# A change to a kernel

A Trainium2 kernel in raw Bass. Each change is traced through the code before it is run; then its result is given, and at the end why.

## The inputs

From the reference program:

~~~python
kernel_name = 'mk_hybrid_d1_jaxref_r4_32e7fc'
~~~

The reference program's inputs, by name, type and shape:

~~~text
L0_attn_a_x: float32 [4, 512, 512]
L0_attn_a_w_in: float32 [6144, 512]
L0_attn_a_w_out: float32 [512, 2048]
L0_attn_b_Wqa: float32 [512, 384]
L0_attn_b_Wqb: float32 [384, 2048]
L0_attn_b_Wkva: float32 [512, 192]
L0_attn_b_Wkvb: float32 [128, 3072]
L0_attn_b_Wo: float32 [2048, 512]
L0_ffn_gate_w: float32 [512, 8]
L0_ffn_w1: float32 [8, 512, 256]
L0_ffn_b1: float32 [8, 256]
L0_ffn_w2: float32 [8, 256, 512]
L0_ffn_b2: float32 [8, 512]
L0_ffn_shared_w1: float32 [512, 512]
L0_ffn_shared_b1: float32 [512]
L0_ffn_shared_w2: float32 [512, 512]
L0_ffn_shared_b2: float32 [512]
~~~

## The kernel

This version passes the check below. Parts that the changes do not touch are left out, as marked.

~~~python
from contextlib import ExitStack
import numpy as np
import concourse.bass as bass
from concourse import mybir
F32 = mybir.dt.float32
F32R = mybir.dt.float32r
ALU = mybir.AluOpType
ACT = mybir.ActivationFunctionType
AX = mybir.AxisListType
P = 128
D = 512
KD = D // P
B = 4
S = 512
NT = S // P
H = 16
DH = 128
HALF = 64
QUARTER = 32
KQ = 3
E = 8
NE = E + 2
HF = 256
KH = HF // P
# ... lines 25 to 28 left out
HI, LO = 0, 1
# ... lines 30 to 33 left out
S_AT = [0, 128, 384, 768]
S_COLS = 1280
def product(nc, out, hi, lo, mov_hi, mov_lo, first, last):
    nc.tensor.matmul(out, hi, mov_hi, start=first, stop=False)
    nc.tensor.matmul(out, hi, mov_lo, start=False, stop=False)
    return nc.tensor.matmul(out, lo, mov_hi, start=False, stop=last)
def constants(nc, pool, m):
    nc.gpsimd.memset(m.ident[:, :], 0.0).then_inc(m.const_set, 1)
    nc.gpsimd.memset(m.mask[:, :], 0.0).then_inc(m.const_set, 1)
    nc.gpsimd.memset(m.pt_hi[:, PT_ZERO:PT_ZERO + P].bitcast(F32), 0.0).then_inc(m.const_set, 1)
    nc.gpsimd.memset(m.pt_lo[:, PT_ZERO:PT_ZERO + P].bitcast(F32), 0.0).then_inc(m.const_set, 1)
# ... lines 45 to 58 stand in the diff
    c = B * r + b
    for t in range(NT):
        if tile_loaded:
# ... lines 62 to 89 left out
def norm_tile_vector(nc, dve, m, n, r, b, t):
# ... lines 91 to 93 left out
    at = (slice(None), b, slice(None), slice(t * P, t * P + P))
    nc.vector.tensor_tensor(m.xT[LO][at], norm_bank(m, r, t)[:, :].rearrange("p (k n) -> p k n", k=KD),
                            m.xT[HI][at].bitcast(F32), ALU.subtract).then_inc(n.xt_lo, 1)
# ... lines 97 to 99 left out
def norm_tile_scalar(nc, act, m, n, r, b, t):
    act.wait_ge(n.turned, NT * (B * r + b) + t + 1)
    nc.scalar.activation(m.xT[HI][:, b, :, t * P:t * P + P],
                         norm_bank(m, r, t)[:, :].rearrange("p (k n) -> p k n", k=KD),
                         ACT.Copy).then_inc(n.xt_hi, 1)
def norm_tile_tensor(nc, pe, m, n, r, b, t):
# ... lines 106 to 109 left out
    for k in range(KD):
        last = nc.tensor.transpose(norm_bank(m, r, t)[:, k * P:k * P + P],
                                   m.xn[:, t % 2, k * P:k * P + P], m.ident[:, :])
    last.then_inc(n.turned, 1)
OPEN = -1
def nothing(*_):
    pass
# ... lines 117 to 124 stand in the diff
        pe.wait_ge(a.q_lo, u + 1)
        pe.wait_ge(a.k_lo, u + 1)
        k_hi, k_lo = keys(b)
        for t in range(NT):
            out, n = scores_of(m, t)
            at = slice(t * P, t * P + P)
            product(nc, out, m.q[HI][:, at], m.q[LO][:, at], k_hi[:, 0:n], k_lo[:, 0:n],
                    True, True).then_inc(a.scores_done, 1)
    def turn(u):
        pe.wait_ge(a.probs_ready, NT * (u + 1))
        for group in ((0,), (1,), (3, 2)):
            col = 0
            for j in group:
                for t in range(j, NT):
                    last = nc.tensor.transpose(m.bank[min(j, 2)][:, col:col + P],
# ... lines 140 to 153 stand in the diff
        if tiles[0] == 0:
            pe.wait_ge(a.o_lo, v + 1)
        for t in tiles:
            ge(pe, a.y_added, NT * v + t - 1)
# ... lines 158 to 164 stand in the diff
            ge(pe, a.nope_out, s)
# ... lines 166 to 183 stand in the diff
        else:
            for k in range(KD):
                at = slice(512 + k * DH, 512 + k * DH + DH)
# ... lines 187 to 217 stand in the diff
            scores(u, bu)
# ... lines 219 to 262 stand in the diff
        act.wait_ge(a.w_loaded, 16 * h + 16)
        if again:
            act.wait_ge(a.proj_done, proj * B * h - (1 if mla else 0))
        else:
            free(0)
    if mla and part == 1 and again:
        act.wait_ge(a.proj_done, proj * B * h)
    src, dst = parts[part]
    if mla and part == 2:
        act.wait_ge(a.wo_loaded, 16 * h + 16)
        if again:
            act.wait_ge(a.combined, h)
        nc.scalar.activation(m.w[HI][:, dst[0]:dst[1]], m.wo_raw[:, 0:D], ACT.Copy).then_inc(a.w_hi, 1)
# ... lines 276 to 296 stand in the diff
            at = m.s[:, S_AT[t]:S_AT[t] + (t + 1) * P]
            nc.scalar.activation(at, at, ACT.Exp, bias=m.top[:, b, t:t + 1], scale=-1.0,
                                 accum_out=m.rowsum[:, b, t:t + 1]).then_inc(a.probs_ready, 1)
    def probs_hi(u):
# ... lines 301 to 307 stand in the diff
        ahead = mla and new and b == B - 1 and not last_head(h)
        if fresh:
            split_w(h, 0, n1)
        if n1:
# ... lines 312 to 318 stand in the diff
            if mla:
                nc.scalar.activation(m.qf[0:HALF, :], m.bank[3][0:HALF, :], ACT.Copy).then_inc(a.nope_out, 1)
                if ahead:
                    split_w(h + 1, 0, True)
            else:
                nc.scalar.activation(m.q[HI][:, :], m.bank[3][:, :], ACT.Copy).then_inc(a.q_hi, 1)
# ... lines 325 to 327 left out
        if new:
            act.wait_ge(a.proj_done, proj * s + 2)
            if mla:
                nc.scalar.activation(m.xT[HI][0:HALF, b, KQ, :], m.bank[4][0:HALF, :], ACT.Copy).then_inc(a.k_hi, 1)
                if b == 0:
                    act.wait_ge(a.combined, h + 1)
                    if n1:
                        act.wait_ge(a.y_done, 16 * h - 8)
# ... lines 336 to 339 left out
                nc.scalar.activation(m.q[HI][:, :], m.qf[:, :], ACT.Copy).then_inc(a.q_hi, 1)
                if b == 0:
                    nc.scalar.activation(m.wo[HI][:, one(h % 2), :], m.bank[3][:, :].rearrange("p (a n) -> p a n", a=1),
                                         ACT.Copy).then_inc(a.wo_hi, 1)
                if ahead:
                    split_w(h + 1, 1, True)
                    split_w(h + 1, 2, True)
                if mid:
# ... lines 348 to 358 stand in the diff
            ge(act, a.y_done, 4 * u)
            nc.scalar.activation(m.o[HI][:, :], m.bank[5][:, :], ACT.Copy).then_inc(a.o_hi, 1)
        if mid and not new:
# ... lines 362 to 383 stand in the diff
            n = (t + 1) * P
            nc.vector.tensor_tensor_reduce(
                out=m.s[:, S_AT[t]:S_AT[t] + n], in0=out[:, 0:n], in1=m.mask[:, S - n:S], scale=-SCALE,
                scalar=FLT_MAX, op0=ALU.add, op1=ALU.min, accum_out=m.top[:, b, t:t + 1]).then_inc(a.masked, 1)
    def add_output(v, b, tiles):
        for t in tiles:
            dve.wait_ge(a.y_done, NT * v + t + 1)
# ... lines 391 to 393 left out
    def probs_lo(u):
        for g, (dst, n, src) in enumerate(((0, 512, 0), (512, 384, 1), (1024, 384, 2))):
            dve.wait_ge(a.pt_hi, 3 * u + g + 1)
            nc.vector.tensor_tensor(m.pt_lo[:, dst:dst + n], m.bank[src][:, 0:n],
# ... lines 398 to 404 stand in the diff
            dve.wait_ge(a.scores_done, NT * (u + 1))
        if n2:
            nc.vector.reciprocal(m.inv[:, bv, :], m.rowsum[:, bv, :]).then_inc(a.inverted, 1)
        if n1:
            mask_and_max(u, bu)
        if new and mla:
            dve.wait_ge(a.proj_done, proj * s + 1)
# ... lines 412 to 423 left out
        if new:
            dve.wait_ge(a.k_hi, s + 1)
            if mla:
                rest(m.xT[LO][0:HALF, b, KQ, :], m.bank[4][0:HALF, :], m.xT[HI][0:HALF, b, KQ, :], a.k_lo)
                if b == 0:
                    dve.wait_ge(a.wo_hi, h + 1)
# ... lines 430 to 434 left out
            if mid:
                mid()
            hook(b, 2)
        if n2:
            add_output(v, bv, (2, 3))
        if n1:
            dve.wait_ge(a.o_hi, u + 1)
# ... lines 442 to 468 stand in the diff
    nc.gpsimd.tensor_tensor(m.w[LO][:, at], raw[:, src[0]:src[1]], m.w[HI][:, at].bitcast(F32),
                            ALU.subtract).then_inc(a.w_lo, 1)
# ... lines 471 to 486 stand in the diff
            pool.wait_ge(a.rope_out, s + 1)
            ge(pool, a.q_lo, s)
            ge(pool, a.v_lo, s)
            if b == 0:
                pool.wait_ge(a.w_lo, 3 * (h + 1))
            nc.gpsimd.tensor_tensor(m.qf[HALF:P, :], m.ra[HALF:P, :], m.rb[HALF:P, :],
                                    ALU.add).then_inc(a.rope_added, 1)
            ahead = b == B - 1 and not last_head(h)
            if ahead:
                pool.wait_ge(a.rope_added, s + 1)
                rest_w(h + 1, 0)
            pool.wait_ge(a.q_hi, s + 1)
            nc.gpsimd.tensor_tensor(m.q[LO][:, :], m.qf[:, :], m.q[HI][:, :].bitcast(F32),
                                    ALU.subtract).then_inc(a.q_lo, 1)
            if ahead:
                rest_w(h + 1, 1)
                rest_w(h + 1, 2)
# ... lines 504 to 523 stand in the diff
    return slice(i, i + 1) if isinstance(i, int) else bass.ds(i, 1)
def ge(eng, sem, value):
    if not isinstance(value, int) or value > 0:
        eng.wait_ge(sem, value)
# ... lines 528 to 532 left out
LATENT_BANK = [0, 1, 2, 5, 6]
def latent_tensor(nc, pe, m, l, f, input_ready, first):
    for b in range(B):
        input_ready(b)
        for c in range(KQ + 2):
            if b == 0 and c == 0:
                pe.wait_ge(l.w_lo, 1)
            if b == 0 and c == KQ - 1:
                pe.wait_ge(f.y_added, NT * B * NE)
            if b == 0 and c == KQ:
                pe.wait_ge(l.w_lo, 2)
            if b:
                if c <= KQ:
                    pe.wait_ge(l.lo, (KQ + 1) * (b - 1) + c + 1)
                else:
                    pe.wait_ge(l.rope_out, b)
            for k in range(KD):
                at = slice(k * 384 + c * P, k * 384 + c * P + P) if c < KQ else \
                    slice(k * 192 + HALF * (c - KQ), k * 192 + HALF * (c - KQ) + P)
                w = m.w if c < KQ else m.wo1
                last = product(nc, m.bank[LATENT_BANK[c]][:, :], w[HI][:, at], w[LO][:, at],
# ... lines 554 to 559 left out
        for t in range(NT):
            last = nc.tensor.transpose(m.bank[7][:, t * P:t * P + P], m.ckv32[:, t * P:t * P + P], m.ident[:, :])
# ... lines 562 to 586 left out
def latent_vector(nc, dve, m, l, first):
# ... lines 588 to 591 left out
    for b in range(B):
# ... lines 593 to 596 left out
        for c in range(KQ + 1):
            dve.wait_ge(l.hi, (KQ + 1) * b + c + 1)
            lo, hi = (m.xT[LO][:, b, c, :], m.xT[HI][:, b, c, :]) if c < KQ else (m.ckv[LO][:, b, :], m.ckv[HI][:, b, :])
# ... lines 600 to 604 left out
    for p, (lo, hi, raw, n) in enumerate(((m.w[LO], m.w[HI], m.w_raw, 1536), (m.wo1[LO], m.wo1[HI], m.wo_raw, 768))):
# ... lines 606 to 625 left out
GROUP = 32
BIAS_ROWS = 3 * GROUP
def gate_vector(nc, dve, m, g, b):
# ... lines 629 to 655 left out
    then(nc.vector.tensor_tensor(m.pick2[:, :, :], m.pick2[:, :, :], wide(m.top2), ALU.mult))
    then(nc.vector.tensor_tensor(m.gates[:, b * NT:(b + 1) * NT, 2:NE], m.pick1[:, :, :], m.pick2[:, :, :], ALU.add))
# ... lines 658 to 663 stand in the diff
    then(nc.vector.tensor_tensor(lo, gates, hi.bitcast(F32), ALU.subtract))
    assert count[0] == CHAIN * (b + 1)
Y_BANK = [2, 5, 6, 7]
W1_PARTS = [slice(0, KD * HF // 2), slice(KD * HF // 2, KD * HF)]
def expert_tensor(nc, pe, m, f, g, input_ready, first=nothing, after=nothing):
    def up(s, e, b, hook=nothing):
        for j in range(KH):
            ge(pe, f.gelu_done, KH * s - KH + j + 1)
            for k in range(KD):
                if b == 0 and j == 0 and k % (KD // 2) == 0:
                    pe.wait_ge(f.w1_lo, 2 * e + 1 + k // (KD // 2))
                at = slice(k * HF + j * P, k * HF + j * P + P)
                last = product(nc, m.bank[j][:, :], m.w[HI][:, at], m.w[LO][:, at],
                               m.xT[HI][:, b, k, :], m.xT[LO][:, b, k, :], k == 0, k == KD - 1)
            last.then_inc(f.up_done, 1)
            hook(j)
    def down(u, half, hook=nothing, biases=None):
# ... lines 681 to 683 left out
        for t in range(NT):
            ge(pe, f.y_added, NT * u - NT + t + 1)
            for k in range(KH):
                at = slice(t * P, t * P + P)
                last = product(nc, m.bank[Y_BANK[t]][:, :], m.h[HI][:, half, k, at], m.h[LO][:, half, k, at],
                               m.wo[HI][:, k, :], m.wo[LO][:, k, :], k == 0, k == KH - 1 and biases is None)
            if biases is not None:
                last = nc.tensor.matmul(m.bank[Y_BANK[t]][:, :], m.gt[:, t * P:t * P + P], m.b2[:, :],
# ... lines 692 to 694 left out
    def logits(b):
# ... lines 696 to 699 left out
        for k in range(KD):
            for part in (HI, LO):
                last = nc.tensor.matmul(m.bank[3][0:2 * E, :], m.gw[:, k, :], m.xT[part][:, b, k, :],
                                        start=k == 0 and part == HI, stop=k == KD - 1 and part == LO)
        last.then_inc(g.lt_done, 1)
    def turn_logits(b):
        pe.wait_ge(g.lt_out, b + 1)
        ge(pe, g.gt_out, b)
        for t in range(NT):
            last = nc.tensor.transpose(m.bank[4][:, t * 2 * E:t * 2 * E + 2 * E], m.lt[:, t * P:t * P + P],
                                       m.ident[0:2 * E, 0:2 * E])
        last.then_inc(g.logits_done, 1)
    def turn_gates(b):
        pe.wait_ge(g.chain, CHAIN * (b + 1))
        for t in range(NT):
            last = nc.tensor.transpose(m.bank[4][0:BIAS_ROWS, t * P:t * P + P], m.packed[:, t, :].bitcast(F32),
                                       m.ident[:, :])
        last.then_inc(g.gt_done, 1)
    def step(e, b, biases=None):
        s = B * e + b
        up(s, e, b, hook=lambda j: turn_gates(biases) if biases is not None and j == 0 else None)
        if b == 1:
            pe.wait_ge(f.w2_lo, e + 1)
        down(s - 1, (b - 1) % 2, biases=biases)
    for b in range(B):
        input_ready(b)
        up(b, 0, b, hook=lambda j: first(b, j))
# ... lines 727 to 736 left out
        up(s, 1, b, hook=lambda j: turn_gates(b - 1) if b and j == 0 else None)
# ... lines 738 to 742 left out
        step(2, b, biases=None if b else B - 1)
# ... lines 744 to 753 left out
    for at in W1_PARTS:
        nc.scalar.activation(m.w[HI][:, at], m.w_raw[:, at], ACT.Copy).then_inc(f.w1_hi, 1)
    nc.scalar.activation(m.bias[:, :], m.b1[:, one(e), :], ACT.Copy).then_inc(f.bias_set, 1)
def expert_scalar(nc, act, m, f, g, a, first=nothing, mid=nothing, after=nothing):
    def step(e, b, n1, logits=False, gates=None, hook=nothing):
        s = B * e + b
        hook(b, OPEN)
        if b == 0 and n1:
            act.wait_ge(f.up_done, KH * s)
            split_w1(nc, act, m, f, e)
        if logits:
            act.wait_ge(g.lt_done, b + 1)
            nc.scalar.activation(m.lt[:, :], m.bank[3][0:2 * E, :], ACT.Copy).then_inc(g.lt_out, 1)
        act.wait_ge(f.bias_set, e + 1)
        for j in range(KH):
            act.wait_ge(f.up_done, KH * s + j + 1)
            ge(act, f.h_lo, KH * s - KH + j + 1)
            nc.scalar.activation(m.hid[:, j, :], m.bank[j][:, :], ACT.Gelu,
                                 bias=m.bias[:, j:j + 1]).then_inc(f.gelu_done, 1)
            act.wait_ge(f.gelu_done, KH * s + j + 1)
            if j == 0 and not (isinstance(e, int) and s < 2):
                act.wait_ge(f.y_done, NT * (s - 1))
            nc.scalar.activation(m.h[HI][:, b % 2, j, :], m.hid[:, j, :], ACT.Copy).then_inc(f.h_hi, 1)
            if j == 0 and gates is not None:
                act.wait_ge(g.gt_done, gates + 1)
                nc.scalar.activation(m.gt[:, :], m.bank[4][0:BIAS_ROWS, :], ACT.Copy).then_inc(g.gt_out, 1)
            hook(b, j)
        hook(b, 2)
        hook(b, 3)
        if b == 0:
            act.wait_ge(f.w2_loaded, 16 * e + 16)
            if n1:
                act.wait_ge(f.y_done, NT * s)
            else:
                act.wait_ge(a.y_done, NT * B * H)
            nc.scalar.activation(m.wo[HI][:, :, :], m.wo_raw[:, :].rearrange("p (k n) -> p k n", k=KH), ACT.Copy).then_inc(f.w2_hi, 1)
        if logits:
            act.wait_ge(g.chain, CHAIN * b + GAP)
            nc.scalar.activation(m.gap_exp[:, :], m.gap[:, :], ACT.Exp).then_inc(g.exp_done, 1)
    for b in range(B):
        step(0, b, False, hook=first)
    for b in range(B):
        step(1, b, True, logits=True, gates=b - 1 if b else None)
    for b in range(B):
        step(2, b, True, gates=None if b else B - 1)
# ... lines 799 to 805 left out
def expert_vector(nc, dve, m, f, g, first=nothing, mid=nothing, after=nothing):
# ... lines 807 to 812 left out
    def step(e, b, n1, gates=False, hook=nothing):
        s = B * e + b
        hook(b, OPEN)
        for j in range(KH):
            dve.wait_ge(f.h_hi, KH * s + j + 1)
            nc.vector.tensor_tensor(m.h[LO][:, b % 2, j, :], m.hid[:, j, :], m.h[HI][:, b % 2, j, :].bitcast(F32),
                                    ALU.subtract).then_inc(f.h_lo, 1)
            hook(b, j)
        if gates:
            gate_vector(nc, dve, m, g, b)
        if n1:
            add(s - 1, (b - 1) % B, e if b else e - 1, (0, 1))
        hook(b, 2)
        if n1:
            add(s - 1, (b - 1) % B, e if b else e - 1, (2, 3))
        hook(b, 3)
# ... lines 829 to 831 left out
        step(1, b, True, gates=True)
# ... lines 833 to 844 left out
def expert_gpsimd(nc, pool, m, f):
    def expert(e):
        for part, at in enumerate(W1_PARTS):
            pool.wait_ge(f.w1_hi, 2 * e + part + 1)
            nc.gpsimd.tensor_tensor(m.w[LO][:, at], m.w_raw[:, at], m.w[HI][:, at].bitcast(F32),
                                    ALU.subtract).then_inc(f.w1_lo, 1)
        pool.wait_ge(f.w2_hi, e + 1)
        nc.gpsimd.tensor_tensor(m.wo[LO][:, :, :], m.wo_raw[:, :].rearrange("p (k n) -> p k n", k=KH),
                                m.wo[HI][:, :, :].bitcast(F32), ALU.subtract).then_inc(f.w2_lo, 1)
    expert(0)
    with pool.Fori(1, NE) as e:
        expert(e)
# ... lines 857 to 863 stand in the diff
        sp.dma_start(m.w_raw[:, 0:KD * HF], w1[one(e), :, :].rearrange("e p n -> p (e n)")).then_inc(f.w1_loaded, 16)
        if not first:
            sp.wait_ge(f.w2_lo, e)
        sp.dma_start(m.wo_raw[:, :], w2[one(e), :, :].rearrange("e p n -> p (e n)")).then_inc(f.w2_loaded, 16)
    expert(0, True)
    with sp.Fori(1, NE) as e:
# ... lines 870 to 881 left out
class AttendSems:
    def __init__(self, sem, mla):
        self.w_loaded = sem("w_loaded")
        self.wo_loaded = sem("wo_loaded")
        self.w_hi = sem("w_hi")
        self.w_lo = sem("w_lo")
        self.wo_hi = sem("wo_hi")
        self.wo_lo = sem("wo_lo")
        self.proj_done = sem("proj_done")
        self.q_hi = sem("q_hi")
        self.q_lo = sem("q_lo")
        self.k_hi = sem("k_hi")
        self.k_lo = sem("k_lo")
        self.v_hi = sem("v_hi")
        self.v_lo = sem("v_lo")
# ... lines 897 to 903 left out
        self.av_done = sem("av_done")
        self.o_hi = sem("o_hi")
# ... lines 906 to 920 stand in the diff
        self.w_hi = sem("w_hi")
        self.w_lo = sem("w_lo")
        self.done = sem("done")
        self.hi = sem("hi")
        self.lo = sem("lo")
# ... lines 926 to 942 left out
class ExpertSems:
    def __init__(self, sem):
# ... lines 945 to 954 left out
        self.h_lo = sem("h_lo")
        self.y_done = sem("y_done")
# ... lines 957 to 963 stand in the diff
        def pair(name, shape):
            return [sb(name + "_hi", shape, F32R), sb(name + "_lo", shape, F32R)]
        def named(prefix):
            return lambda name: ctx.enter_context(nc.semaphore(f"{prefix}_{name}"))
        m = Buffers()
        m.x = sb("x", [P, B * NT, D])
        m.xT = pair("xT", [P, B, KD, S])
        m.ident = sb("ident", [P, P])
# ... lines 972 to 974 left out
        m.wo_raw = sb("wo_raw", [P, 2 * D])
        m.wo = pair("wo", [P, 2, D])
# ... lines 977 to 991 left out
        m.stats = sb("stats", [P, B, NT, 6])
        m.moments = sb("moments", [P, B, NT, 2])
        m.var, m.root, m.rstd0, m.rstd = (sb(n, [P, B, NT]) for n in ("var", "root", "rstd0", "rstd"))
        m.newt = sb("newt", [P, B, 3, NT])
        m.ckv = pair("ckv", [P, B, S])
        m.ckv32 = m.s[:, 0:S]
# ... lines 998 to 1013 stand in the diff
        m.bank = [ctx.enter_context(nc.psum_tensor(f"bank{i}", [P, 512], F32)) for i in range(8)]
# ... lines 1015 to 1022 stand in the diff
        lat = LatentSems(named("latent"))
        g = [GateSems(named(f"gate{i}")) for i in range(2)]
        f = [ExpertSems(named(f"expert{i}")) for i in range(2)]
        A_END, F_END = NT * B * H, NT * B * NE
        block = ctx.enter_context(nc.Block())
        @block.sync
        def _(sp):
            def load_x(b):
                sp.dma_start(m.x[:, b * NT:(b + 1) * NT, :],
                             x_in[b, :, :].rearrange("(t p) d -> p t d", p=P)).then_inc(x_loaded[b], 16)
# ... lines 1033 to 1038 stand in the diff
            sp.dma_start(m.b1[:, :, :], b1).then_inc(small_loaded, 16)
# ... lines 1040 to 1046 stand in the diff
            sp.wait_ge(f[0].w2_lo, NE)
            sp.dma_start(m.wo_raw[:, 0:768], wkva).then_inc(lat.wkva_loaded, 16)
            sp.wait_ge(lat.w_lo, 2)
            load_head(sp, m, a2, wb, wob, 0)
            attend_sync(nc, sp, m, a2, True, wb, wob)
            expert_sync(nc, sp, m, f[1], a2, w1, w2)
            for b in range(B - 1):
                sp.wait_ge(f[1].y_added, F_END - NT * (B - 1 - b))
                sp.dma_start(out[b, :, :].rearrange("(t p) d -> p t d", p=P),
                             m.x[:, b * NT:(b + 1) * NT, :]).then_inc(stored, 16)
            for t in range(NT):
                sp.wait_ge(f[1].y_added, F_END - NT + t + 1)
                sp.dma_start(out[B - 1, t * P:(t + 1) * P, :], m.x[:, (B - 1) * NT + t, :]).then_inc(stored, 16)
            sp.wait_ge(stored, 16 * (B - 1 + NT))
        @block.gpsimd
# ... lines 1062 to 1067 stand in the diff
            expert_gpsimd(nc, pool, m, f[0])
            latent_gpsimd(nc, pool, m, lat, a2, lambda: [rest_weights(nc, pool, m, a2, True, 0, part) for part in range(3)])
            attend_gpsimd(nc, pool, m, a2, True)
            pool.wait_ge(a2.q_lo, B * H)
# ... lines 1072 to 1077 left out
        def woven(r, stats, start, tile):
            def first(b, i):
# ... lines 1080 to 1123 left out
        def _(dve):
# ... lines 1125 to 1132 left out
            def both(r):
# ... lines 1134 to 1150 left out
            nc.vector.tensor_tensor(m.b2[second, :], m.b2_raw[second, :], m.b2[second, :].bitcast(F32),
                                    ALU.subtract).then_inc(m.b2_split, 1)
            expert_vector(nc, dve, m, f[0], g[0], woven(1, stats(1), start(1), tile(1)), both(2), tiles(2))
            latent_vector(nc, dve, m, lat, woven(2, stats(2), start(2), tile(2)))
            dve.wait_ge(small_loaded, SMALL)
# ... lines 1156 to 1159 left out
        def _(pe):
# ... lines 1161 to 1172 left out
                return after
            def latents_ready(b):
                last = b if b == 0 else B - 1
# ... lines 1176 to 1183 stand in the diff
                pe.wait_ge(a2.k_lo, B * H)
            pe.wait_ge(m.const_set, CONSTS)
            for t in range(NT):
                tile(0)(0, t)
            attend_tensor(nc, pe, m, a1, False, ready_and_banks, woven(0, nothing, nothing, tile(0)), behind(1, a1_banks))
            expert_tensor(nc, pe, m, f[0], g[0], ready(1), woven(1, nothing, nothing, tile(1)),
# ... lines 1190 to 1192 left out
            expert_tensor(nc, pe, m, f[1], g[1], ready(3), woven(3, nothing, nothing, tile(3)))
def kernel(**inputs):
    import concourse.bacc as bacc
    from concourse.bass_utils import run_bass_kernel_spmd
    def arr(name):
        return np.asarray(inputs[name])
# ... lines 1199 to 1205 stand in the diff
    wqb = arr("L0_attn_b_Wqb").reshape(KQ, P, H, DH)[:, :, :, order].transpose(2, 1, 0, 3).reshape(H, P, KQ * DH)
    wkvb = arr("L0_attn_b_Wkvb").reshape(P, H, HALF + DH)
    wb = np.concatenate([wqb, wkvb[:, :, :HALF].transpose(1, 0, 2), wkvb[:, :, HALF:].transpose(1, 2, 0)], axis=2)
    wkva = arr("L0_attn_b_Wkva")[:, np.concatenate([np.arange(P), P + turned])]
    wob = arr("L0_attn_b_Wo").reshape(H, DH, D)
    sw1, sb1, sw2 = arr("L0_ffn_shared_w1"), arr("L0_ffn_shared_b1"), arr("L0_ffn_shared_w2")
    w1 = np.concatenate([sw1.reshape(D, 2, HF).transpose(1, 0, 2), arr("L0_ffn_w1")])
    w1 = w1.reshape(NE, KD, P, HF).transpose(0, 2, 1, 3).reshape(NE, P, KD * HF)
    b1 = np.concatenate([sb1.reshape(2, HF), arr("L0_ffn_b1")]).reshape(NE, KH, P).transpose(2, 0, 1)
    w2 = np.concatenate([sw2.reshape(2, HF, D), arr("L0_ffn_w2")])
    w2 = w2.reshape(NE, KH, P, D).transpose(0, 2, 1, 3).reshape(NE, P, KH * D)
    b2 = np.concatenate([arr("L0_ffn_shared_b2")[None], arr("L0_ffn_b2")])
    b2 = np.tile(np.concatenate([b2, np.zeros((GROUP - E - 1, D), np.float32)]), (3, 1))
    inv_freq = (1.0 / np.float32(10000.0) ** (np.arange(QUARTER, dtype=np.float32) * np.float32(2.0 / HALF))).astype(np.float32)
# ... lines 1220 to 1226 stand in the diff
    }
    nc = bacc.Bacc("TRN2", target_bir_lowering=False, num_devices=1)
    args = [nc.dram_tensor("dram_" + k, v.shape, mybir.dt.from_np(v.dtype), kind="ExternalInput").ap() for k, v in arrays.items()]
    args.append(nc.dram_tensor("dram_out", (B, S, D), F32, kind="ExternalOutput").ap())
    program(nc, *args)
    r = run_bass_kernel_spmd(nc, [{"dram_" + k: v for k, v in arrays.items()}], core_ids=[0])
    return r.results[0]["dram_out"]
~~~

## The check

Each version is built for the chip and then run in the instruction-level simulator with its race detector on. The run must end, and the outputs must be finite and agree with the reference within bounds. A version can fail by a data race, a semaphore race, a deadlock, NaN or inf, wrong values, a read of memory that it has not written, or a refusal by the build. The simulator fills memory that was never written with NaN and refuses most reads of bytes that still belong to an earlier tile.

## Change 1, to the kernel above

~~~diff
--- before.py
+++ after.py
@@ -45,14 +45,13 @@
     for e in range(E):
         nc.gpsimd.memset(m.ramp[:, :, e:e + 1], float(E - e)).then_inc(m.const_set, 1)
     nc.gpsimd.memset(m.gates[:, :, 0:2], 1.0).then_inc(m.const_set, 1)
-    nc.gpsimd.memset(m.packed[:, :, :].bitcast(F32), 0.0).then_inc(m.const_set, 1)
     pool.wait_ge(m.const_set, 2)
     nc.gpsimd.affine_select(out=m.ident[:, :], in_=m.ident[:, :], compare_op=ALU.not_equal, fill=1.0,
                             base=0, pattern=[[-1, P]], channel_multiplier=1).then_inc(m.const_set, 1)
     tri = m.mask[:, S - P:S]
     nc.gpsimd.affine_select(out=tri, in_=tri, compare_op=ALU.is_ge, fill=-BIG,
                             base=0, pattern=[[-1, P]], channel_multiplier=1).then_inc(m.const_set, 1)
-CONSTS = 4 + E + 2 + 2
+CONSTS = 4 + E + 1 + 2
 def norm_bank(m, r, t):
     return m.bank[(6 if r == 0 else 3) + t % 2]
 def norm_stats_vector(nc, dve, m, n, r, b, tile_loaded=None):
@@ -117,8 +116,37 @@
 def scores_of(m, t):
     n = max(256, (t + 1) * P)
     return m.bank[max(t - 1, 0)][:, (256 if t == 1 else 0):(256 if t == 1 else 0) + n], n
+def over_heads(eng, mla, steps):
+    steps(0, 0)
+    if mla:
+        with eng.Fori(1, H - 1) as h:
+            steps(h, None)
+        steps(H - 1, None)
+        return
+    steps(1, 1)
+    with eng.Fori(1, H // 2 - 1) as pair:
+        steps(2 * pair, 0)
+        steps(2 * pair + 1, 1)
+    steps(H - 2, 0)
+    steps(H - 1, 1)
+def slot_of(h, odd):
+    return h % 2 if odd is None else odd
+def before(h, odd):
+    return h - 1, None if odd is None else 1 - odd
+def values_of(m, odd, b):
+    return (m.ckv[HI][:, b, :], m.ckv[LO][:, b, :]) if odd else (m.v[HI][:, :], m.v[LO][:, :])
+def pair_values(h, odd, b):
+    return 8 * (h - odd) + 4 * b + 4
+def value_weights(m, part):
+    both = (m.w[HI][:, 1024:1536], m.w[LO][:, 1024:1536]) if part == 0 else \
+        (m.vw2[HI][:, :], m.vw2[LO][:, :])
+    return both
+def values_bank(m, half, odd):
+    return m.bank[3 + half][:, :].rearrange("p (t n) -> p t n", t=2)[:, :, odd * DH:odd * DH + DH]
+def values_part(values, half):
+    return values[:, half * 2 * DH:(half + 1) * 2 * DH].rearrange("p (t n) -> p t n", t=2)
 def attend_tensor(nc, pe, m, a, mla, input_ready, first=nothing, after=nothing):
-    parts = 3
+    parts = a.parts
     def keys(b):
         return (m.xT[HI][:, b, KQ, :], m.xT[LO][:, b, KQ, :]) if mla else (m.k[HI][:, :], m.k[LO][:, :])
     def scores(u, b):
@@ -140,14 +168,15 @@
                                                m.s[:, S_AT[t] + j * P:S_AT[t] + j * P + P], m.ident[:, :])
                     col += P
             last.then_inc(a.pt_done, 1)
-    def times_v(u):
-        pe.wait_ge(a.v_lo, u + 1)
+    def times_v(u, h, odd, b):
+        pe.wait_ge(a.v_lo, u + 1 if mla else pair_values(h, odd, b))
+        v_hi, v_lo = values_of(m, odd, b)
         for j in range(NT):
             if j < 3:
                 pe.wait_ge(a.pt_lo, 3 * u + j + 1)
             src, q0, n = PT_MOV[j]
             at = slice(j * DH, j * DH + DH)
-            last = product(nc, m.bank[5][:, q0:q0 + n], m.v[HI][:, at], m.v[LO][:, at],
+            last = product(nc, m.bank[5][:, q0:q0 + n], v_hi[:, at], v_lo[:, at],
                            m.pt_hi[:, src:src + n], m.pt_lo[:, src:src + n], j == 0, j == NT - 1)
         last.then_inc(a.av_done, 1)
     def output(v, slot, tiles):
@@ -158,7 +187,7 @@
             at = slice(t * P, t * P + P)
             product(nc, m.bank[6 + t % 2][:, :], m.o[HI][:, at], m.o[LO][:, at],
                     m.wo[HI][:, slot, :], m.wo[LO][:, slot, :], True, True).then_inc(a.y_done, 1)
-    def project_q(s, h, b):
+    def project_q(s, h, odd, b):
         if b == 0:
             pe.wait_ge(a.w_lo, parts * h + 1)
         if mla:
@@ -166,18 +195,25 @@
             ge(pe, a.rope_out, s)
             if b == 1:
                 pe.wait_ge(a.wo_lo, h + 1)
-        else:
-            ge(pe, a.vt_copied, s)
+        elif odd and b == 0:
+            pe.wait_ge(a.v_lo, pair_values(h, odd, B - 1) - 2)
+        elif not odd and b:
+            pe.wait_ge(a.v_lo, pair_values(h, odd, b - 1) - 2)
         kn = KQ if mla else KD
         for k in range(kn):
             at = slice(k * DH, k * DH + DH)
             last = product(nc, m.bank[3][:, :], m.w[HI][:, at], m.w[LO][:, at],
                            m.xT[HI][:, b, k, :], m.xT[LO][:, b, k, :], k == 0, k == kn - 1)
         last.then_inc(a.proj_done, 1)
-    def project_k(s, h, b):
+    def project_k(s, h, odd, b):
         if b == 0:
             pe.wait_ge(a.w_lo, parts * h + 2)
-        ge(pe, a.k_lo if mla else a.v_lo, s)
+        if mla:
+            ge(pe, a.k_lo, s)
+        elif odd and b == 0:
+            pe.wait_ge(a.v_lo, pair_values(h, odd, B - 1))
+        elif not odd and b:
+            pe.wait_ge(a.v_lo, pair_values(h, odd, b - 1))
         if mla:
             last = product(nc, m.bank[4][0:HALF, :], m.w[HI][:, 512:512 + HALF], m.w[LO][:, 512:512 + HALF],
                            m.ckv[HI][:, b, :], m.ckv[LO][:, b, :], True, True)
@@ -187,31 +223,29 @@
                 last = product(nc, m.bank[4][:, :], m.w[HI][:, at], m.w[LO][:, at],
                                m.xT[HI][:, b, k, :], m.xT[LO][:, b, k, :], k == 0, k == KD - 1)
         last.then_inc(a.proj_done, 1)
-    def project_v(s, h, b):
-        if b == 0:
-            pe.wait_ge(a.w_lo, parts * h + 3)
-        pe.wait_ge(a.q_lo, s + 1)
-        for k in range(KD):
-            at = slice(1024 + k * DH, 1024 + k * DH + DH)
-            last = product(nc, m.bank[3][:, :], m.w[HI][:, at], m.w[LO][:, at],
-                           m.xT[HI][:, b, k, :], m.xT[LO][:, b, k, :], k == 0, k == KD - 1)
-        last.then_inc(a.proj_done, 1)
+    def project_v(s, h, b, half):
+        pe.wait_ge(a.k_lo if half else a.q_lo, s + 1)
+        for i in range(2):
+            t = 2 * half + i
+            for k in range(KD):
+                if b == 0 and half == 0 and i == 0 and k % 2 == 0:
+                    pe.wait_ge(a.vw_lo, h + 1 + k // 2)
+                w_hi, w_lo = value_weights(m, k // 2)
+                at = slice(k % 2 * 2 * DH, (k % 2 + 1) * 2 * DH)
+                last = product(nc, m.bank[3 + half][:, i * 2 * DH:(i + 1) * 2 * DH],
+                               m.xT[HI][:, b, k, t * P:t * P + P], m.xT[LO][:, b, k, t * P:t * P + P],
+                               w_hi[:, at], w_lo[:, at], k == 0, k == KD - 1)
+        last.then_inc(a.v_done, 1)
     def combine(s, h):
         pe.wait_ge(a.w_lo, parts * h + 3)
         pe.wait_ge(a.nope_out, s + 1)
         pe.wait_ge(a.rope_out, s + 1)
         product(nc, m.bank[3][:, :], m.w[HI][:, 576:576 + DH], m.w[LO][:, 576:576 + DH],
                 m.w[HI][:, 1024:1536], m.w[LO][:, 1024:1536], True, True).then_inc(a.combined, 1)
-    def turn_v(s):
-        pe.wait_ge(a.vt_copied, s + 1)
-        pe.wait_ge(a.k_lo, s + 1)
-        for t in range(NT):
-            last = nc.tensor.transpose(m.bank[4][:, t * DH:t * DH + DH], m.vt[:, t * P:t * P + P], m.ident[:, :])
-        last.then_inc(a.v_turned, 1)
-    def step(h, b, n1, n2, new=True, hook=nothing):
+    def step(h, odd, b, n1, n2, new=True, hook=nothing):
         s = 4 * h + b
         u, v = s - 1, s - 2
-        bu, slot = (b - 1) % B, (h if b >= 2 else h - 1) % 2
+        bu, slot = (b - 1) % B, slot_of(*((h, odd) if b >= 2 else before(h, odd)))
         if mla and isinstance(h, int) and h == 0:
             input_ready(b)
         if n1:
@@ -219,44 +253,43 @@
         if not mla and isinstance(h, int) and h == 0:
             input_ready(b)
         if new and mla:
-            project_q(s, h, b)
+            project_q(s, h, odd, b)
         if n2:
             if b == 2:
                 pe.wait_ge(a.wo_lo, h + 1)
             output(v, slot, (0, 1))
         if new and not mla:
-            project_q(s, h, b)
+            project_q(s, h, odd, b)
         hook(b, 0)
         if n1:
             turn(u)
         if new:
-            project_k(s, h, b)
+            project_k(s, h, odd, b)
             hook(b, 1)
             if not mla:
-                project_v(s, h, b)
+                if not odd:
+                    project_v(s, h, b, 0)
                 hook(b, 2)
             elif b == 0:
                 combine(s, h)
         if n2 and mla:
             output(v, slot, (2, 3))
         if n1:
-            times_v(u)
+            times_v(u, *((h, odd) if b else before(h, odd)), bu)
         if n2 and not mla:
             output(v, slot, (2, 3))
-        if new and not mla:
-            turn_v(s)
+        if new and not mla and not odd:
+            project_v(s, h, b, 1)
         hook(b, 3)
-    for b in range(B):
-        step(0, b, b >= 1, b >= 2, hook=first)
-    with pe.Fori(1, H - 1) as h:
+    def steps(h, odd):
+        begins = isinstance(h, int) and h == 0
         for b in range(B):
-            step(h, b, True, True)
-    for b in range(B):
-        step(H - 1, b, True, True)
+            step(h, odd, b, b >= 1 or not begins, b >= 2 or not begins, hook=first if begins else nothing)
+    over_heads(pe, mla, steps)
     after(0)
-    step(H, 0, True, True, new=False)
+    step(H, 0, 0, True, True, new=False)
     after(1)
-    step(H, 1, False, True, new=False)
+    step(H, 0, 1, False, True, new=False)
 def split_weights(nc, act, m, a, mla, h, part, again, free=nothing):
     parts, proj = weight_parts(mla), a.projections
     if part == 0:
@@ -276,21 +309,23 @@
     else:
         nc.scalar.activation(m.w[HI][:, dst[0]:dst[1]], m.w_raw[:, src[0]:src[1]], ACT.Copy).then_inc(a.w_hi, 1)
 def attend_scalar(nc, act, m, a, mla, free, first=nothing, mid=nothing, after=nothing):
-    parts = weight_parts(mla)
-    proj = 2 if mla else 3
+    proj = a.projections
     def split_w(h, part, again):
         split_weights(nc, act, m, a, mla, h, part, again, free)
-    def split_last(h, again):
-        if not mla:
-            act.wait_ge(a.wo_loaded, 16 * h + 16)
-            if again:
-                act.wait_ge(a.y_done, 16 * h - 8)
-            else:
-                free(1)
-        split_w(h, 2, again)
-        if not mla:
-            nc.scalar.activation(m.wo[HI][:, one(h % 2), :], m.wo_raw[:, 0:D].rearrange("p (a n) -> p a n", a=1),
-                                 ACT.Copy).then_inc(a.wo_hi, 1)
+    def split_wo(h, odd, again):
+        act.wait_ge(a.wo_loaded, 16 * h + 16)
+        if again:
+            act.wait_ge(a.y_done, 16 * h - 8)
+        else:
+            free(1)
+        nc.scalar.activation(m.wo[HI][:, one(odd), :], m.wo_raw[:, 0:D].rearrange("p (a n) -> p a n", a=1),
+                             ACT.Copy).then_inc(a.wo_hi, 1)
+    def split_vw(h, again):
+        act.wait_ge(a.vw_loaded, 8 * h + 16)
+        if again:
+            act.wait_ge(a.v_done, 4 * h)
+        for part in range(2):
+            nc.scalar.activation(value_weights(m, part)[HI], m.vw_raw[:, part, :], ACT.Copy).then_inc(a.vw_hi, 1)
     def exps(u, b):
         for t in range(NT):
             act.wait_ge(a.masked, NT * u + t + 1)
@@ -301,7 +336,7 @@
         for g, (dst, n, src) in enumerate(((0, 512, 0), (512, 384, 1), (1024, 384, 2))):
             act.wait_ge(a.pt_done, 3 * u + g + 1)
             nc.scalar.activation(m.pt_hi[:, dst:dst + n], m.bank[src][:, 0:n], ACT.Copy).then_inc(a.pt_hi, 1)
-    def step(h, b, n1, new=True, mid=None, hook=nothing):
+    def step(h, odd, b, n1, new=True, mid=None, hook=nothing):
         s = 4 * h + b
         u, bu = s - 1, (b - 1) % B
         fresh = new and b == 0 and not mla
@@ -312,7 +347,9 @@
             exps(u, bu)
         if fresh:
             split_w(h, 1, n1)
-            split_last(h, n1)
+            if not n1:
+                split_vw(h, False)
+            split_wo(h, odd, n1)
         hook(b, OPEN)
         if new:
             act.wait_ge(a.proj_done, proj * s + 1)
@@ -348,11 +385,11 @@
                     mid()
             else:
                 nc.scalar.activation(m.k[HI][:, :], m.bank[4][:, :], ACT.Copy).then_inc(a.k_hi, 1)
+                if odd and b == 1 and not last_head(h):
+                    split_vw(h + 1, True)
                 hook(b, 1)
                 if mid:
                     mid()
-                act.wait_ge(a.proj_done, proj * s + 3)
-                nc.scalar.activation(m.vt[:, :], m.bank[3][:, :], ACT.Copy).then_inc(a.vt_copied, 1)
                 hook(b, 2)
         if n1:
             act.wait_ge(a.av_done, u + 1)
@@ -362,22 +399,24 @@
             mid()
         if new and mla:
             nc.scalar.activation(m.v[HI][:, :], m.ctok[:, b, :], ACT.Copy).then_inc(a.v_hi, 1)
-        if new and not mla:
-            act.wait_ge(a.v_turned, s + 1)
-            nc.scalar.activation(m.v[HI][:, :], m.bank[4][:, :], ACT.Copy).then_inc(a.v_hi, 1)
+        if new and not mla and not odd:
+            for half in range(2):
+                act.wait_ge(a.v_done, 4 * h + 2 * b + half + 1)
+                for other in range(2):
+                    nc.scalar.activation(values_part(values_of(m, other, b)[HI], half), values_bank(m, half, other),
+                                         ACT.Copy).then_inc(a.v_hi, 1)
         hook(b, 3)
-    for b in range(B):
-        step(0, b, b >= 1, hook=first)
-    with act.Fori(1, H - 1) as h:
+    def steps(h, odd):
+        begins = isinstance(h, int) and h == 0
         for b in range(B):
-            step(h, b, True)
-    for b in range(B):
-        step(H - 1, b, True, mid=(lambda: mid(0)) if b == B - 1 else None)
+            step(h, odd, b, b >= 1 or not begins, hook=first if begins else nothing,
+                 mid=(lambda: mid(0)) if last_head(h) and b == B - 1 else None)
+    over_heads(act, mla, steps)
     after(0)
-    step(H, 0, True, new=False, mid=lambda: mid(1))
+    step(H, 0, 0, True, new=False, mid=lambda: mid(1))
     after(1)
 def attend_vector(nc, dve, m, a, mla, first=nothing, mid=nothing, after=nothing):
-    proj = 2 if mla else 3
+    proj = a.projections
     def mask_and_max(u, b):
         for t in range(NT):
             out, _ = scores_of(m, t)
@@ -398,7 +437,7 @@
                                     m.pt_hi[:, dst:dst + n].bitcast(F32), ALU.subtract).then_inc(a.pt_lo, 1)
     def rest(out, bank, hi, done):
         return nc.vector.tensor_tensor(out, bank, hi.bitcast(F32), ALU.subtract).then_inc(done, 1)
-    def step(h, b, n1, n2, new=True, mid=None, hook=nothing):
+    def step(h, odd, b, n1, n2, new=True, mid=None, hook=nothing):
         s = 4 * h + b
         u, v, bu, bv = s - 1, s - 2, (b - 1) % B, (b - 2) % B
         if n1:
@@ -442,27 +481,29 @@
             rest(m.o[LO][:, :], m.bank[5][:, :], m.o[HI][:, :], a.o_lo)
         if mid and not new:
             mid()
-        if new and not mla:
-            dve.wait_ge(a.v_hi, s + 1)
-            rest(m.v[LO][:, :], m.bank[4][:, :], m.v[HI][:, :], a.v_lo)
+        if new and not mla and not odd:
+            for half in range(2):
+                for other in range(2):
+                    dve.wait_ge(a.v_hi, pair_values(h, odd, b) - 3 + 2 * half + other)
+                    hi, lo = (values_part(part, half) for part in values_of(m, other, b))
+                    rest(lo, values_bank(m, half, other), hi, a.v_lo)
         hook(b, 3)
-    for b in range(B):
-        step(0, b, b >= 1, b >= 2, hook=first)
-    with dve.Fori(1, H - 1) as h:
+    def steps(h, odd):
+        begins = isinstance(h, int) and h == 0
         for b in range(B):
-            step(h, b, True, True)
-    for b in range(B):
-        step(H - 1, b, True, True, mid=(lambda: mid(0)) if b == B - 1 else None)
+            step(h, odd, b, b >= 1 or not begins, b >= 2 or not begins, hook=first if begins else nothing,
+                 mid=(lambda: mid(0)) if last_head(h) and b == B - 1 else None)
+    over_heads(dve, mla, steps)
     after(0)
-    step(H, 0, True, True, new=False, mid=lambda: mid(1))
+    step(H, 0, 0, True, True, new=False, mid=lambda: mid(1))
     after(1)
-    step(H, 1, False, True, new=False)
+    step(H, 0, 1, False, True, new=False)
 def weight_parts(mla):
     if mla:
         return ((0, 384), (0, 384)), ((384, 576), (512, 704)), ((0, 512), (1024, 1536))
-    return tuple(((512 * i, 512 * i + 512),) * 2 for i in range(3))
+    return tuple(((512 * i, 512 * i + 512),) * 2 for i in range(2))
 def rest_weights(nc, pool, m, a, mla, h, part):
-    pool.wait_ge(a.w_hi, 3 * h + part + 1)
+    pool.wait_ge(a.w_hi, a.parts * h + part + 1)
     src, dst = weight_parts(mla)[part]
     at = slice(dst[0], dst[1])
     raw = m.wo_raw if mla and part == 2 else m.w_raw
@@ -471,16 +512,25 @@
 def attend_gpsimd(nc, pool, m, a, mla):
     def rest_w(h, part):
         rest_weights(nc, pool, m, a, mla, h, part)
-    def rest_wo(h):
+    def rest_vw(h):
+        for part in range(2):
+            pool.wait_ge(a.vw_hi, h + part + 1)
+            hi, lo = value_weights(m, part)
+            nc.gpsimd.tensor_tensor(lo, m.vw_raw[:, part, :], hi.bitcast(F32), ALU.subtract).then_inc(a.vw_lo, 1)
+    def rest_wo(h, odd):
         pool.wait_ge(a.wo_hi, h + 1)
-        at = one(h % 2)
+        at = one(odd)
         nc.gpsimd.tensor_tensor(m.wo[LO][:, at, :], m.wo_raw[:, 0:D].rearrange("p (a n) -> p a n", a=1),
                                 m.wo[HI][:, at, :].bitcast(F32), ALU.subtract).then_inc(a.wo_lo, 1)
-    def head(h):
+    def head(h, odd):
         if not mla:
-            for part in range(3):
+            for part in range(a.parts):
                 rest_w(h, part)
-            rest_wo(h)
+            if isinstance(h, int) and h == 0:
+                rest_vw(h)
+            rest_wo(h, odd)
+            if odd and not last_head(h):
+                rest_vw(h + 1)
             return
         for b in range(B):
             s = 4 * h + b
@@ -504,20 +554,28 @@
             pool.wait_ge(a.v_hi, s + 1)
             nc.gpsimd.tensor_tensor(m.v[LO][:, :], m.ctok[:, b, :], m.v[HI][:, :].bitcast(F32),
                                     ALU.subtract).then_inc(a.v_lo, 1)
-    head(0)
-    with pool.Fori(1, H - 1 if mla else H) as h:
-        head(h)
-    if mla:
-        head(H - 1)
+    over_heads(pool, mla, head)
 def load_head(sp, m, a, w_dram, wo_dram, h):
     sp.dma_start(m.w_raw[:, 0:w_dram.shape[2]], w_dram[one(h), :, :].rearrange("h p n -> p (h n)")).then_inc(a.w_loaded, 16)
     sp.dma_start(m.wo_raw[:, 0:D], wo_dram[one(h), :, :].rearrange("h p n -> p (h n)")).then_inc(a.wo_loaded, 16)
-def attend_sync(nc, sp, m, a, mla, w_dram, wo_dram):
-    with sp.Fori(1, H) as h:
-        sp.wait_ge(a.w_lo, 3 * h)
-        if not mla:
-            sp.wait_ge(a.wo_lo, h)
-        load_head(sp, m, a, w_dram, wo_dram, h)
+def load_values(sp, m, a, wv_dram, pair):
+    sp.dma_start(m.vw_raw, wv_dram[one(pair), :, :].rearrange("h p (a n) -> p (h a) n", a=2)).then_inc(a.vw_loaded, 16)
+def attend_sync(nc, sp, m, a, mla, w_dram, wo_dram, wv_dram=None):
+    def head(h, odd):
+        if not (isinstance(h, int) and h == 0):
+            sp.wait_ge(a.w_lo, a.parts * h)
+            if not mla:
+                sp.wait_ge(a.wo_lo, h)
+            load_head(sp, m, a, w_dram, wo_dram, h)
+    if mla:
+        over_heads(sp, mla, head)
+        return
+    head(1, 1)
+    with sp.Fori(1, H // 2) as pair:
+        sp.wait_ge(a.vw_lo, 2 * pair)
+        load_values(sp, m, a, wv_dram, pair)
+        head(2 * pair, 0)
+        head(2 * pair + 1, 1)
 def last_head(h):
     return isinstance(h, int) and h == H - 1
 def one(i):
@@ -658,6 +716,8 @@
     gates = m.gates[:, b * NT:(b + 1) * NT, 1:NE]
     hi, again, lo = (m.packed[:, :, i * GROUP:i * GROUP + E + 1] for i in range(3))
     ge(dve, g.gt_done, b)
+    if b == 0:
+        dve.wait_ge(m.packed_zeroed, 1)
     nc.vector.tensor_copy(again, gates).then_inc(g.chain, 1)
     count[0] += 1
     then(nc.vector.tensor_copy(hi, gates))
@@ -857,7 +917,7 @@
 def expert_sync(nc, sp, m, f, a, w1, w2):
     def expert(e, first):
         if first:
-            sp.wait_ge(a.w_lo, 3 * H)
+            sp.wait_ge(a.w_lo, a.parts * H)
             sp.wait_ge(a.wo_lo, H)
         else:
             sp.wait_ge(f.w1_lo, 2 * e)
@@ -906,15 +966,18 @@
         self.o_lo = sem("o_lo")
         self.y_done = sem("y_done")
         self.y_added = sem("y_added")
-        self.projections = 2 if mla else 3
+        self.projections = 2
+        self.parts = 3 if mla else 2
         if mla:
             self.combined = sem("combined")
             self.nope_out = sem("nope_out")
             self.rope_out = sem("rope_out")
             self.rope_added = sem("rope_added")
         else:
-            self.vt_copied = sem("vt_copied")
-            self.v_turned = sem("v_turned")
+            self.v_done = sem("v_done")
+            self.vw_loaded = sem("vw_loaded")
+            self.vw_hi = sem("vw_hi")
+            self.vw_lo = sem("vw_lo")
 class LatentSems:
     def __init__(self, sem):
         self.w_loaded = sem("w_loaded")
@@ -957,7 +1020,7 @@
         self.y_added = sem("y_added")
 class Buffers:
     pass
-def program(nc, x_in, wa, woa, wqa, wkva, wb, wob, rope, gate, w1, b1, w2, b2, out):
+def program(nc, x_in, wa, wva, woa, wqa, wkva, wb, wob, rope, gate, w1, b1, w2, b2, out):
     with ExitStack() as ctx:
         def sb(name, shape, dt=F32):
             return ctx.enter_context(nc.sbuf_tensor(name, shape, dt))
@@ -998,16 +1061,17 @@
         m.ctok = sb("ctok", [P, B, S])
         m.rope = sb("rope", [P, 2, S])
         m.qf, m.ra, m.rb = (sb(n, [P, S]) for n in ("qf", "ra", "rb"))
-        m.vt = m.qf
         m.gw_raw = sb("gw_raw", [P, KD, E])
         m.gw = sb("gw", [P, KD, 2 * E], F32R)
         m.b1 = sb("b1", [P, NE, KH])
         m.bias = sb("bias", [P, KH])
         m.b2 = sb("b2", [BIAS_ROWS, D], F32R)
+        m.vw_raw = m.ctok[:, 2:4, :]
+        m.vw2 = pair("vw2", [P, D])
         m.b2_raw = m.ctok[0:BIAS_ROWS, 0, :]
         m.lt = m.ctok[0:2 * E, 1, :]
         m.gt = m.pt_hi[0:BIAS_ROWS, 0:S]
-        m.packed = sb("packed", [P, NT, BIAS_ROWS], F32R)
+        m.packed = m.vw2[HI][:, 0:NT * BIAS_ROWS].rearrange("p (t n) -> p t n", t=NT)
         m.gates = sb("gates", [P, B * NT, NE])
         m.ramp, m.logits, m.pick1, m.pick2 = (sb(n, [P, NT, E]) for n in ("ramp", "logits", "pick1", "pick2"))
         m.top1, m.top2, m.rank, m.gap, m.gap_exp = (sb(n, [P, NT]) for n in ("top1", "top2", "rank", "gap", "gap_exp"))
@@ -1015,8 +1079,8 @@
         m.const_set = ctx.enter_context(nc.semaphore("const_set"))
         x_loaded = [ctx.enter_context(nc.semaphore(f"x_loaded{b}")) for b in range(B)]
         x0_loaded = [ctx.enter_context(nc.semaphore(f"x0_loaded{t}")) for t in range(NT)]
-        small_loaded, m.gw_split, m.b2_split, stored = (
-            ctx.enter_context(nc.semaphore(n)) for n in ("small_loaded", "gw_split", "b2_split", "stored"))
+        small_loaded, m.packed_zeroed, m.gw_split, m.b2_split, stored = (
+            ctx.enter_context(nc.semaphore(n)) for n in ("small_loaded", "packed_zeroed", "gw_split", "b2_split", "stored"))
         SMALL = 16 * 5
         n = NormSems(named("norm"))
         a1, a2 = AttendSems(named("attn"), False), AttendSems(named("mla"), True)
@@ -1033,6 +1097,7 @@
             for t in range(NT):
                 sp.dma_start(m.x[:, t, :], x_in[0, t * P:(t + 1) * P, :]).then_inc(x0_loaded[t], 16)
             load_head(sp, m, a1, wa, woa, 0)
+            load_values(sp, m, a1, wva, 0)
             for b in range(1, B):
                 load_x(b)
             sp.dma_start(m.gw_raw[:, :, :], gate).then_inc(small_loaded, 16)
@@ -1040,7 +1105,7 @@
             sp.dma_start(m.b2_raw, b2).then_inc(small_loaded, 16)
             sp.dma_start(m.rope[HALF:P, 0, :], rope[0, :, :]).then_inc(small_loaded, 16)
             sp.dma_start(m.rope[HALF:P, 1, :], rope[1, :, :]).then_inc(small_loaded, 16)
-            attend_sync(nc, sp, m, a1, False, wa, woa)
+            attend_sync(nc, sp, m, a1, False, wa, woa, wva)
             expert_sync(nc, sp, m, f[0], a1, w1, w2)
             sp.wait_ge(f[0].w1_lo, 2 * NE)
             sp.dma_start(m.w_raw[:, :], wqa).then_inc(lat.w_loaded, 16)
@@ -1062,6 +1127,8 @@
         def _(pool):
             constants(nc, pool, m)
             attend_gpsimd(nc, pool, m, a1, False)
+            pool.wait_ge(a1.v_done, B * H)
+            nc.gpsimd.memset(m.packed.bitcast(F32), 0.0).then_inc(m.packed_zeroed, 1)
             pool.wait_ge(m.gw_split, 1)
             nc.gpsimd.tensor_tensor(m.gw[:, :, E:2 * E], m.gw_raw[:, :, :], m.gw[:, :, 0:E].bitcast(F32),
                                     ALU.subtract).then_inc(m.gw_split, 1)
@@ -1176,8 +1243,8 @@
                 pe.wait_ge(lat.lo, (KQ + 1) * (last + 1))
                 pe.wait_ge(lat.rope_lo, last + 1)
             def a1_banks():
-                pe.wait_ge(a1.vt_copied, B * H)
-                pe.wait_ge(a1.v_lo, B * H)
+                pe.wait_ge(a1.q_lo, B * H)
+                pe.wait_ge(a1.k_lo, B * H)
             def a2_banks():
                 pe.wait_ge(a2.nope_out, B * H)
                 pe.wait_ge(a2.rope_out, B * H)
@@ -1199,7 +1266,9 @@
     def tiles(w, cols):
         return w.reshape(-1, P, cols).transpose(1, 0, 2)
     c = np.ascontiguousarray
-    w_in = arr("L0_attn_a_w_in").reshape(H, 3, DH, KD, P).transpose(0, 4, 1, 3, 2).reshape(H, P, 3 * KD * DH)
+    w_in = arr("L0_attn_a_w_in").reshape(H, 3, DH, KD, P)
+    wqk = w_in[:, 0:2].transpose(0, 4, 1, 3, 2).reshape(H, P, 2 * KD * DH)
+    wv = w_in[:, 2].reshape(H // 2, 2, DH, KD, P).transpose(0, 4, 3, 1, 2).reshape(H // 2, P, 2 * KD * DH)
     wo_a = arr("L0_attn_a_w_out").T.reshape(H, DH, D)
     turned = np.concatenate([np.arange(0, HALF, 2), np.arange(1, HALF, 2)])
     order = np.concatenate([np.arange(HALF), HALF + turned])
@@ -1220,7 +1289,7 @@
     freqs = inv_freq[:, None] * np.arange(S, dtype=np.float32)[None, :]
     rope = np.stack([np.concatenate([np.cos(freqs), np.cos(freqs)]), np.concatenate([np.sin(freqs), -np.sin(freqs)])]).astype(np.float32)
     arrays = {
-        "x_in": c(arr("L0_attn_a_x")), "wa": c(w_in), "woa": c(wo_a),
+        "x_in": c(arr("L0_attn_a_x")), "wa": c(wqk), "wva": c(wv), "woa": c(wo_a),
         "wqa": c(tiles(arr("L0_attn_b_Wqa"), 384).reshape(P, -1)), "wkva": c(tiles(wkva, 192).reshape(P, -1)),
         "wb": c(wb), "wob": c(wob), "rope": c(rope), "gate": c(tiles(arr("L0_ffn_gate_w"), E)),
         "w1": c(w1), "b1": c(b1), "w2": c(w2), "b2": c(b2),
~~~

### Trace

1. The diff in order.
 - `constants`: the memset of `m.packed` goes; CONSTS drops by one.
 - New helpers: `over_heads`, `slot_of`, `before`, `values_of`, `pair_values`, `value_weights`, `values_bank`, `values_part`.
 - Tensor queue: `times_v(u, h, odd, b)`; `project_q/k` wait on `v_lo` by pair; `project_v` makes V for two heads in banks 3 and 4; `turn_v` goes; the tail calls become `step(H, 0, 0, ...)`.
 - Scalar queue: `split_wo`, `split_vw`, four V copies per even step. Vector queue: four V remainders.
 - `weight_parts` has two parts without mla; GpSimd gains `rest_vw`; sync gains `load_values`.
 - Gate code waits on `packed_zeroed`; `expert_sync` uses `a.parts * H`.
 - Semaphores `v_done`, `vw_loaded`, `vw_hi`, `vw_lo` appear.
 - Buffers: `vw_raw` over `ctok[:, 2:4]`, new `vw2`, `packed` over `vw2[HI]`.
 - `a1_banks` and the host layouts of `wqk`, `wv` change.

2. Constants. The removed memset was one increment, and `4 + E + 1 + 2` counts one fewer. `packed` is now zeroed after `pool.wait_ge(a1.v_done, B * H)`. V increments are 2 per b over 4 b and 8 even heads, which is 64 = B * H. The last reader of `vw2[HI]` on the Tensor engine is finished by then, and `dve.wait_ge(m.packed_zeroed, 1)` covers the first write to `packed`. It needs 4 * 96 = 384 columns of 512.

3. Host layout. `wv` ends as (pair, P, KD, 2, DH), so column = k * 256 + odd * 128 + d. `value_weights(m, k // 2)` with `at` starting at `k % 2 * 256` matches. Bank columns are i * 256 + odd * 128 + d, and `values_bank` picks exactly `odd * DH` within each of the two 256-column groups. `values_part` puts tile 2 * half + i at 128-column steps, as `times_v` reads them with `j * DH`.

4. The two accumulation groups in a bank. For i = 0 four k-steps finish before i = 1 issues its `start`. The Trainium skill's page on PSUM says that a first-matmul flag clears the bank's written bits and not data; group 0 adds nothing afterwards, so its sums stay.

5. Counts of `v_lo`. Head 0, b = 0: values 1 to 4, `pair_values(0,0,0)` = 4. Head 2, b = 1: 16 + 4 + 4 = 24, and 16 + 8 increments exist then. Head 15, b = 3: 8 * 14 + 16 = 128, the total. The `v_hi` waits start at `pair_values - 3`, so 1, 2, 3, 4 in the first step. `v_done` waits `4 * h + 2 * b + half + 1` give 1 and 2 first, and 63, 64 last.

6. Banks 3 and 4 between steps. Even b > 0 waits for `v_lo` less 2 before bank 3, and all four before bank 4. Odd b = 0 waits for the b = 3 values. For odd b > 0 and a later even b = 0, could the next q overwrite unread q? `scores` runs first with `pe.wait_ge(a.q_lo, u + 1)` and `a.k_lo`, so both old products have been read.

7. Overwrite of `m.v`. The scalar queue passes `act.wait_ge(a.av_done, u + 1)` before its V copies, so `times_v(u)` has read the old b. The `ckv` slots of odd heads are next written an entire head later, after the same wait.

8. Value weights. `vw_loaded` target `8 * h + 16` is 16 for pair 0 and 32 for h = 2. Sync loads pair 1 after `vw_lo` 2, and `split_vw(2, True)` runs in head 1 at b = 1, after `v_done` 8. GpSimd head 1 does `rest_vw(2)`, reaching 4, which lets sync load pair 2. Last: head 13 prepares head 14, and sync waits for `vw_lo` 14 before pair 7, met in head 11. Does any cycle form at start? Scalar order is w parts, vw, wo; GpSimd order is rest_w, rest_vw, rest_wo, the same.

9. A PSUM question: Scalar copies bank 3 for `other = 0`, increments `v_hi`, then copies the same bank for `other = 1`. Vector's wait for the first count lets it read bank 3 at that time. The Trainium skill's PSUM page says that a ScalarE read and a VectorE read in one bank and quadrant collide on the chip, disjoint columns included. This overlap is unordered: no wait keeps Vector back until Scalar's second copy ends. Both are reads, so no value depends on the order in a plain race check; whether the detector counts read against read as a bank conflict is not stated. It stays a possible B.

10. Mla through the shared helpers. Head 0 gets odd = 0, so `values_of` gives `m.v`. Heads 1 to 14 and 15 get None; b = 0 takes `before(h, None)`, which returns None again, so `m.v`. `slot_of` with None gives h % 2. These hold.

11. The mla tail: `step(H, 0, 0, True, True, new=False)`. Here b = 0, so `times_v(u, *before(h, odd), bu)` is called with `before(16, 0)` = (15, 1 - 0) = (15, 1), and bu = 3. The wait is right: `u + 1 if mla`. Then `v_hi, v_lo = values_of(m, odd, b)` with odd = 1 returns `m.ckv[HI][:, 3, :]` and `m.ckv[LO][:, 3, :]`. Nothing in `values_of` tests mla.

12. Are those bytes by chance the same as `m.v`? In mla, `m.v[HI]` is copied from `m.ctok[:, b, :]`, and GpSimd subtracts from the same `ctok`. `ckv` is used by `project_k` as the moving operand with latent channels on partitions and tokens along the free dimension. `times_v` needs tokens of tile j on partitions. `latent_tensor` transposes `ckv32` by 128-column tiles for that turned layout. So the tail multiplies head 15's probabilities of batch 3 by an untransposed latent. The bytes are written and finite, and no writer of `ckv` is active then, so neither a race nor NaN follows. Non-mla needs odd = 1 here and is right.

13. The output slot in the tail is `slot_of(15, 1)` = 1 = 15 % 2, correct. So one full head of sixteen is wrong over all 512 tokens of batch 3; it is added to `x` and passes through the final experts.

14. Other places. `expert_sync` waits 32 for a1 and 48 for a2, the totals made. `a1_banks` waits q_lo and k_lo 64, the final readers of banks 3 and 4. `vw_raw` lies on ctok rows 2 and 3, apart from `b2_raw` and `lt`. SBUF grows by 4096 - 1536 = 2560 bytes per partition; the total cannot be formed from the printed lines.

15. Weighing. The wrong operand in mla's tail is certain on every schedule, and hi/lo splitting everywhere suggests a close comparison. The read-read overlap in banks 3 and 4 comes earlier, but counts only if the detector flags reads. The forecast is finite, wrong values in batch 3.

Verdict before the run: it gives wrong values (chance of passing: 4 in 100).

### Result

The version failed with a data race.

~~~text
PsumBankConflict: PSUM bank conflict (core 0): DVE READ(bank3) and the earlier Activation READ(bank3) both use PSUM bank 3, partitions 0-31, and nothing orders them: the earlier instruction is Activation instruction #19 and engine DVE is only synchronized with Activation instructions through #18.
Prior Instruction I-568 : ACT Activation out=[dt.float32r@ckv_hi_set:[[2048, 128], [1, 256]]] in=[dt.float32@bank3_set+128:[[512, 128], [256, 2], [1, 128]], 0, 1, 0] func=ActivationFunctionType.Copy  update:S[attn_v_hi]++1
Current Instruction I-2951 : DVE TensorTensor wait:S[attn_v_hi]>=1 out=[dt.float32r@hq_lo_set+1024:[[2048, 128], [1, 256]]] in=[dt.float32@bank3_set:[[512, 128], [256, 2], [1, 128]], dt.float32@hq_hi_set+1024:[[2048, 128], [1, 256]]] op=AluOpType.subtract  update:S[attn_v_lo]++1
~~~

## Trying a fix

Step 9 found it: Activation #19 is the `other = 1` read of bank 3, while the Vector subtraction waits only for `attn_v_hi` 1, reached after #18. Both copies of each half must be counted. Steps 11 and 12 name a second fault, mla's tail operand, mended too.

~~~diff
--- before.py
+++ after.py
@@ -171,5 +171,5 @@
     def times_v(u, h, odd, b):
         pe.wait_ge(a.v_lo, u + 1 if mla else pair_values(h, odd, b))
-        v_hi, v_lo = values_of(m, odd, b)
+        v_hi, v_lo = values_of(m, odd and not mla, b)
         for j in range(NT):
             if j < 3:
@@ -484,6 +484,6 @@
         if new and not mla and not odd:
             for half in range(2):
+                dve.wait_ge(a.v_hi, pair_values(h, odd, b) - 2 + 2 * half)
                 for other in range(2):
-                    dve.wait_ge(a.v_hi, pair_values(h, odd, b) - 3 + 2 * half + other)
                     hi, lo = (values_part(part, half) for part in values_of(m, other, b))
                     rest(lo, values_bank(m, half, other), hi, a.v_lo)
~~~

The waits become 2 and 4 in the first step and 126 and 128 for the last pair, all reached by Scalar without waiting on `v_lo`, so no cycle forms. Scalar then works on bank 4 while Vector reads bank 3. Mla always takes `m.v`. No buffer or count is added. The remaining risk is a left-out line that still assumes the old projection counts, or another fault that the early stop hid. Chance of passing: 85 in 100.

The patched version passed the check.

The run confirms that the two hunks together pass the check; it was not made on a chip. The wait hunk cures the conflict in bank 3 and the same gap in bank 4. It gives up only the overlap of Vector's first remainder with Scalar's second copy from that bank. The `odd and not mla` hunk was not run alone, so its need rests on the code.

## Why change 1 failed

The rule goes by bank and partitions, not by columns; it comes from the message and from the Trainium skill's page on PSUM. Before the change, one Scalar copy took V out of bank 4 in each step, and `dve.wait_ge(a.v_hi, s + 1)` waited for it.

On a chip the results can be wrong: that page reports that ScalarE-read with VectorE-read on one bank and quadrant raises `PSUM_COLLISION`, and that colliding readers mostly get wrong data.

The trace in hindsight. Step 9 found the exact pair, then weakened it: "Both are reads, so no value depends on the order in a plain race check". The PSUM page that it cited names ScalarE-read with VectorE-read and wrong data for colliding readers. Whether the detector counts reads was left open, and the check's list does not name bank conflicts; the run shows that two unordered reads of one bank are reported, and as a data race.

Step 15 then ranked the wrong values of the mla tail above it. The printed waits leave the bank 3 overlap unordered in the first even step, b = 0, long before that tail.

The tail's fault, in steps 11 and 12, follows from the code, but the failing run stopped before it and no run showed it. The patched version does not have it: `values_of(m, odd and not mla, b)` gives `m.v` there.

To carry over. When one PSUM bank is evacuated in several pieces by ScalarE and the remainders are taken by VectorE, check that every ScalarE read and every VectorE read of that bank on the same 32 partitions are ordered, one way or the other. A wait for just the piece that VectorE needs leaves ScalarE's later reads unordered with it; two reads at disjoint columns still conflict.
